# A change to a kernel

A Trainium2 kernel in Tile for eight cores. Each change is traced through the code before it is run; then its result is given, and at the end why.

## The inputs

From the reference program:

~~~python
kernel_name = 'mk_perceiver_d1_seqx_r2_7d2ef6'
~~~

The reference program's inputs, by name, type and shape, before any split over the cores:

~~~text
x: bfloat16 [8, 64, 512]
ctx_768: bfloat16 [8, 1601, 384]
L0_xattn_Wq: bfloat16 [512, 512]
L0_xattn_bq: bfloat16 [512]
L0_xattn_Wk: bfloat16 [512, 384]
L0_xattn_bk: bfloat16 [512]
L0_xattn_Wv: bfloat16 [512, 384]
L0_xattn_bv: bfloat16 [512]
L0_xattn_Wo: bfloat16 [512, 512]
L0_xattn_bo: bfloat16 [512]
L0_attn_Wq: bfloat16 [512, 512]
L0_attn_bq: bfloat16 [512]
L0_attn_Wk: bfloat16 [512, 512]
L0_attn_bk: bfloat16 [512]
L0_attn_Wv: bfloat16 [512, 512]
L0_attn_bv: bfloat16 [512]
L0_attn_Wo: bfloat16 [512, 512]
L0_attn_bo: bfloat16 [512]
L0_ffn_Wg: bfloat16 [8, 512]
L0_ffn_We: bfloat16 [8, 512, 512]
L0_ffn_be: bfloat16 [8, 512]
~~~

## The kernel

This version passes the check below.

~~~python
import concourse.bass as bass
import concourse.tile as tile
from concourse import mybir
from concourse.masks import make_identity
BF = mybir.dt.bfloat16
F32 = mybir.dt.float32
I32 = mybir.dt.int32
A = mybir.AluOpType
AF = mybir.ActivationFunctionType
PE = mybir.EngineType.PE
AX = mybir.AxisListType
NKV, D, T = 1601, 512, 64
SCALE = 1.0 / float(32.0 ** 0.5)
NT = 13
REM = NKV - 128 * (NT - 1)
CH = [0, 256, 768, 1280, NKV]
CORES = ("core_a", "core_b", "hbm")
def input_shard_spec():
    return {"x": (CORES, None, None), "ctx_768": (CORES, None, None)}
def msz(jt):
    return 128 if jt < NT - 1 else REM
def kernel(tc, ins, outs):
    nc = tc.nc
    out = outs[0]
    x, ctx = ins["x"], ins["ctx_768"]
    mm = nc.tensor.matmul
    def acc(o, l, r, start=False, stop=False):
        mm(o, l, r, start=start, stop=stop, skip_group_check=True)
    with (
        tc.sbuf_pool(name="const", bufs=1) as cp,
        tc.sbuf_pool(name="small", bufs=2) as sp,
        tc.sbuf_pool(name="pt", bufs=3) as ptp,
        tc.psum_pool(name="psO", bufs=1) as psO,
        tc.psum_pool(name="psK", bufs=2) as psK,
    ):
        nc.scalar.preload_act_table_set("natural_log_exp_and_others")
        warm = cp.tile([128, 512], BF, name="warm")
        nc.vector.memset(warm[:], 0.0)
        xP = cp.tile([128, 256], BF, name="xP")
        for h in range(2):
            nc.scalar.dma_start(out=xP[64 * h:64 * h + 64, :], in_=x[0, :, 256 * h:256 * h + 256])
        rows = cp.tile([1, 2, 512], BF, name="rows")
        nc.scalar.dma_start(out=rows[0:1, 0, :], in_=ins["L0_xattn_bk"][:].unsqueeze(0))
        bqr = cp.tile([128, 256], BF, name="bqr")
        nc.vector.memset(bqr[:], 0.0)
        nc.scalar.dma_start(out=bqr[0:2, :], in_=ins["L0_xattn_bq"][:].rearrange("(h c) -> h c", h=2))
        wkT = cp.tile([128, 3, 512], BF, name="wkT")
        wvT = cp.tile([128, 3, 512], BF, name="wvT")
        wqT = cp.tile([128, 4, 512], BF, name="wqT")
        ctxT = cp.tile([128, 3, 1616], BF, name="ctxT")
        nc.sync.dma_start_transpose(out=wkT[:], in_=ins["L0_xattn_Wk"][:, :])
        def ctx_load(c):
            hi = min(CH[c + 1], 1600)
            nc.sync.dma_start_transpose(out=ctxT[:, :, CH[c]:hi], in_=ctx[0, CH[c]:hi, :])
        ctx_load(0)
        ctx_load(1)
        nc.sync.dma_start_transpose(out=wqT[:], in_=ins["L0_xattn_Wq"][:, :])
        nc.sync.dma_start_transpose(out=wvT[:], in_=ins["L0_xattn_Wv"][:, :])
        ctx_load(2)
        ctx_load(3)
        w = {}
        for k in ["L0_xattn_Wo", "L0_attn_Wk", "L0_attn_Wv", "L0_attn_Wq", "L0_attn_Wo"]:
            w[k] = cp.tile([128, 4, 512], BF, name=k)
            nc.sync.dma_start_transpose(out=w[k][:], in_=ins[k][:, :])
        weT = []
        for e in range(8):
            t = cp.tile([128, 4, 512], BF, name=f"weT{e}")
            nc.sync.dma_start_transpose(out=t[:], in_=ins["L0_ffn_We"][e, :, :])
            weT.append(t)
        ident = cp.tile([128, 128], BF, name="ident")
        make_identity(nc, ident[:])
        sel = cp.tile([128, 2, 64], BF, name="sel")
        nc.gpsimd.tensor_tensor(sel[:], ident[:, 0:2].unsqueeze(2).broadcast_to([128, 2, 64]),
                                ident[:, 2:3].unsqueeze(2).broadcast_to([128, 2, 64]), op=A.add)
        ones = cp.tile([128, 128], BF, name="ones")
        nc.vector.memset(ones[:], 1.0)
        eps = cp.tile([128, 1], F32, name="eps")
        nc.vector.memset(eps[:], 1e-5)
        mone = cp.tile([128, 1], F32, name="mone")
        nc.vector.memset(mone[:], -1.0)
        ez = cp.tile([128, 1], F32, name="ez")
        nc.vector.memset(ez[:], 1e-6)
        prow = cp.tile([128, 4, 256], BF, name="prow")
        nc.vector.memset(prow[:], 0.0)
        nc.vector.memset(prow[0:3, 1, :], 1.0)
        rowq = cp.tile([2, 512], BF, name="rowq")
        nc.vector.memset(rowq[:], 1.0)
        be = cp.tile([128, 8, 256], BF, name="be")
        nc.gpsimd.memset(be[:], 0.0)
        wg = cp.tile([8, 512], BF, name="wg")
        nc.gpsimd.dma_start(out=rows[0:1, 1, :], in_=ins["L0_xattn_bv"][:].unsqueeze(0))
        with nc.allow_non_contiguous_dma("one row of ctx"):
            for k in range(3):
                nc.gpsimd.dma_start(
                    out=ctxT[:, k, 1600:1601],
                    in_=ctx[0, 1600:1601, 128 * k:128 * k + 128].rearrange("o p -> p o"),
                )
        V = cp.tile([128, NT, 16, 33], BF, name="V")
        nc.gpsimd.memset(V[:, :, :, 32:33], 1.0)
        for i, k in enumerate(["L0_xattn_bo", "L0_attn_bk", "L0_attn_bv", "L0_attn_bo"]):
            nc.gpsimd.dma_start(out=prow[0:2, i, :], in_=ins[k][:].rearrange("(h c) -> h c", h=2))
        nc.gpsimd.dma_start(out=rowq[0:1, :], in_=ins["L0_attn_bq"][:].unsqueeze(0))
        nc.gpsimd.dma_start(out=be[0:2], in_=ins["L0_ffn_be"][:, :].rearrange("e (h c) -> h e c", h=2))
        nc.gpsimd.dma_start(out=wg[:], in_=ins["L0_ffn_Wg"][:, :])
        vo = cp.tile([128, 8, 2, 32], BF, name="vo")
        nc.gpsimd.memset(vo[:, :, 1, :], 1.0)
        KT = cp.tile([128, 4, NKV], BF, name="KT")
        qT = cp.tile([128, 4, 64], BF, name="qT")
        bT = cp.tile([128, 2, 4], F32, name="bT")
        wgT = cp.tile([128, 4, 8], BF, name="wgT")
        fin = cp.tile([128, 256], BF, name="fin")
        flag = cp.tile([1, 1], I32, name="flag")
        def filler(dst, n, cols=128):
            for _ in range(n):
                acc(dst, warm[:, 0:128], warm[:, 0:cols], start=True, stop=True)
        def layer_norm(src, split=False, mid=None):
            st = sp.tile([128, 2, 6], F32, name="st")
            nc.vector.bn_stats(st[:, 0, :], src)
            nc.vector.tensor_copy(st[0:64, 1, :], st[64:128, 0, :])
            nc.vector.tensor_copy(st[64:128, 1, :], st[0:64, 0, :])
            mv = sp.tile([128, 2], F32, name="mv")
            nc.vector.bn_aggr(mv[:], st[:])
            rs = sp.tile([128, 1], F32, name="rs")
            nc.scalar.activation(rs[:], mv[:, 1:2], AF.Ln, bias=eps[:], scale=1.0)
            nc.scalar.activation(rs[:], rs[:], AF.Exp, scale=-0.5)
            xc = sp.tile([128, 256], F32, name="xc")
            nc.vector.tensor_scalar(xc[:], src, mv[:, 0:1], None, op0=A.subtract)
            if mid is not None:
                mid()
            xn = sp.tile([128, 256], BF, name="xn")
            nc.vector.tensor_scalar_mul(xn[:], xc[:], rs[:])
            if not split:
                return xn
            xl = sp.tile([128, 256], BF, name="xl")
            nc.vector.scalar_tensor_tensor(xl[:], xc[:], rs[:], xn[:], op0=A.mult, op1=A.subtract)
            return xn, xl
        def transpose_x(xn, pool=None, tag="kp", eng=None):
            tp = (pool or psK).tile([128, 2, 2, 64], BF, name=tag)
            for c in range(2):
                nc.tensor.transpose(tp[:, c, :, :], xn[:, 128 * c:128 * c + 128], ident[:])
            xT = sp.tile([128, 2, 2, 64], BF, name="xT")
            (eng or nc.vector.tensor_copy)(xT[:], tp[:])
            return [xT[:, kt % 2, kt // 2, :] for kt in range(4)]
        def kproj(c, m):
            n = CH[c + 1] - CH[c]
            ps = psK.tile([128, 512], F32, name="kp")
            for k in range(3):
                mm(ps[:, 0:n], wkT[:, k, 128 * m:128 * m + 128], ctxT[:, k, CH[c]:CH[c + 1]], start=(k == 0), stop=(k == 2))
            nc.vector.tensor_scalar_add(KT[:, m, CH[c]:CH[c + 1]], ps[:, 0:n], bT[:, 0, m:m + 1])
        def vproj(jt, eng=nc.vector.tensor_copy):
            n = msz(jt)
            ps = psK.tile([128, 512], F32, name="kp")
            for k in range(3):
                mm(ps[0:n, :], ctxT[:, k, 128 * jt:128 * jt + n], wvT[:, k, :], start=(k == 0), stop=(k == 2))
            eng(V[0:n, jt, :, 0:32], ps[0:n, :].rearrange("p (h d) -> p h d", d=32))
        PT = {}
        def scores(g, pool):
            jts = [jt for jt in (2 * g, 2 * g + 1) if jt < NT]
            s = pool.tile([128, 4, 2, 256], F32, name="s")
            p = ptp.tile([128, 2, 4, 256], BF, name="p")
            for half, jt in enumerate(jts):
                n = msz(jt)
                for m in range(4):
                    for b in range(4):
                        mm(s[0:n, b, half, 64 * m:64 * m + 64], KT[32 * b:32 * b + 32, m, 128 * jt:128 * jt + n],
                           qT[32 * b:32 * b + 32, m, :], start=True, stop=True, tile_position=(32 * b, 0))
                PT[jt] = p[0:n, half]
            for half, jt in enumerate(jts):
                n = msz(jt)
                step = 256 if jt < NT - 1 else 128
                for c in range(0, 256, step):
                    nc.scalar.activation(p[0:n, half, :, c:c + step], s[0:n, :, half, c:c + step], AF.Exp, scale=SCALE)
        def pv(O, jt, t, lhs=None, pairs=range(4)):
            n = msz(jt)
            for b in pairs:
                l = PT[jt][:, b, 128 * t:128 * t + 128] if lhs is None else lhs
                acc(O[t][:, 66 * b:66 * b + 66], l,
                    V[0:n, jt, :, :].rearrange("p (t a b) d -> p t b a d", t=2, a=2)[:, t, b],
                    start=(jt == 0 and b == 0), stop=(jt == NT - 1))
        def tail(O, psY, check):
            R = psK.tile([128, 256], F32, name="kp")
            acc(R[:], ident[:], xP[:], start=True)
            acc(R[:], sel[:], prow[:, 0, :])
            woT = w["L0_xattn_Wo"]
            rden = sp.tile([128, 2, 4], F32, name="rden")
            sc = psY.tile([128, 512], F32, name="y3")
            filler(sc[:, 0:128], 7)
            on, oT = {}, {}
            Ov = [O[t][:, 0:264].rearrange("p (b c) -> p b c", c=66) for t in range(2)]
            for t in range(2):
                nc.vector.reciprocal(rden[:, t, :], Ov[t][:, :, 32])
            for t in range(2):
                on[t] = sp.tile([128, 4, 32], BF, name="on")
                for a in range(2):
                    sl = slice(64 * a, 64 * a + 64)
                    nc.vector.tensor_tensor(on[t][sl], Ov[t][sl, :, 33 * a:33 * a + 32],
                                            rden[sl, t].unsqueeze(2).broadcast_to([64, 4, 32]), op=A.mult)
            for t in range(2):
                otp = psY.tile([128, 2, 64], BF, name=f"y{t}")
                nc.tensor.transpose(otp[:], on[t][:], ident[:])
                filler(sc[:, 0:128], 4 if t == 0 else 3)
                oT[t] = sp.tile([128, 2, 64], BF, name="oT")
                nc.vector.tensor_tensor(oT[t][:], otp[:], bT[:, 1, 2 * t:2 * t + 2].unsqueeze(2).broadcast_to([128, 2, 64]), op=A.add)
            for t in range(2):
                for a in range(2):
                    for h in range(2):
                        acc(R[64 * h:64 * h + 64, :], oT[t][:, a, :], woT[:, 2 * t + a, 256 * h:256 * h + 256], stop=(t + a == 2))
            if check:
                ok = sp.tile([128, 2, 8], F32, name="ok")
                okb = sp.tile([128, 8], BF, name="okb")
                dv = rden[:].rearrange("p t b -> p (t b)")
                nc.gpsimd.tensor_scalar(ok[:, 0], dv, 1e-20, None, op0=A.is_ge)
                nc.gpsimd.tensor_scalar(ok[:, 1], dv, 1e20, None, op0=A.is_le)
                nc.gpsimd.tensor_tensor(okb[:], ok[:, 0], ok[:, 1], op=A.mult)
            Kp = psO.tile([128, 256], F32, name="O0")
            Vp = psO.tile([128, 256], F32, name="O1")
            Qp = psY.tile([128, 256], F32, name="y2")
            acc(Kp[:], sel[:], prow[:, 1, :], start=True)
            acc(Vp[:], sel[:], prow[:, 2, :], start=True)
            for g in range(4):
                acc(Qp[:, 64 * g:64 * g + 64], rowq[0:2, 128 * g:128 * g + 128], ones[0:2, 0:64], start=(g == 0))
            filler(sc[:, 0:128], 20)
            xT = transpose_x(layer_norm(R[:]))
            acc(R[:], sel[:], prow[:, 3, :])
            wq2, wk2, wv2, wo2 = (w["L0_attn_" + k] for k in ("Wq", "Wk", "Wv", "Wo"))
            for k in range(4):
                for h in range(2):
                    acc(Kp[64 * h:64 * h + 64, :], xT[k], wk2[:, k, 256 * h:256 * h + 256], stop=(k == 3))
            for k in range(4):
                for h in range(2):
                    acc(Vp[64 * h:64 * h + 64, :], xT[k], wv2[:, k, 256 * h:256 * h + 256], stop=(k == 3))
            for g in range(4):
                for k in range(4):
                    acc(Qp[:, 64 * g:64 * g + 64], wq2[:, k, 128 * g:128 * g + 128], xT[k], stop=(k == 3))
            ek = sp.tile([128, 256], F32, name="ek")
            eq = sp.tile([128, 256], F32, name="eq")
            phk = sp.tile([128, 256], BF, name="phk")
            phq = sp.tile([128, 256], BF, name="phq")
            nc.scalar.activation(ek[:], Kp[:], AF.Exp, bias=mone[:], scale=1.0)
            nc.scalar.copy(vo[:, :, 0, :], Vp[:].rearrange("p (g e) -> p g e", e=32))
            nc.vector.scalar_tensor_tensor(phk[:], ek[:], 1.0, Kp[:], op0=A.min, op1=A.max)
            nc.scalar.activation(eq[:], Qp[:], AF.Exp, bias=mone[:], scale=1.0)
            kv = [psY.tile([128, 2, 64], F32, name=f"y{h}") for h in range(2)]
            for g in range(2):
                for b in range(4):
                    for h in range(2):
                        mm(kv[h][32 * b:32 * b + 32, g, :], phk[64 * h:64 * h + 64, 128 * g + 32 * b:128 * g + 32 * b + 32],
                           vo[64 * h:64 * h + 64, 4 * g + b, :, :], start=True, stop=True, tile_position=(64 * h, 32 * b))
            kvs = [sp.tile([128, 2, 64], BF, name=f"kvs{h}") for h in range(2)]
            nc.scalar.copy(kvs[0][:], kv[0][:])
            nc.vector.tensor_copy(kvs[1][:], kv[1][:])
            nc.vector.scalar_tensor_tensor(phq[:], eq[:], 1.0, Qp[:], op0=A.min, op1=A.max)
            filler(sc[:, 0:128], 8)
            dnp = psO.tile([128, 256], F32, name="O0")
            nmp = psO.tile([128, 256], F32, name="O1")
            for n, dst in ((1, dnp), (0, nmp)):
                for g in range(4):
                    for b in range(4):
                        sl = slice(32 * b, 32 * b + 32)
                        mm(dst[sl, 64 * g:64 * g + 64], kvs[g // 2][sl, g % 2, 32 * n:32 * n + 32],
                           phq[sl, 64 * g:64 * g + 64], start=True, stop=True, tile_position=(32 * b, 32 * b))
            if check:
                okp = psY.tile([1, 8], F32, name="y0")
                mm(okp[:], ones[:, 0:1], okb[:], start=True, stop=True)
            dn = sp.tile([128, 256], F32, name="dn")
            nc.scalar.activation(dn[:], dnp[:], AF.Ln, bias=ez[:], scale=1.0)
            nc.scalar.activation(dn[:], dn[:], AF.Exp, scale=-1.0)
            o2 = sp.tile([128, 256], BF, name="o2")
            nc.vector.tensor_tensor(o2[:], nmp[:], dn[:], op=A.mult)
            if check:
                nc.vector.tensor_reduce(flag[:], okp[:], axis=AX.X, op=A.min)
            filler(sc[:, 0:128], 20)
            for k in range(4):
                for h in range(2):
                    acc(R[64 * h:64 * h + 64, :], o2[:, 64 * k:64 * k + 64], wo2[:, k, 256 * h:256 * h + 256], stop=(k == 3))
            Y = {}
            def bank(es, pool, tag):
                yt = pool.tile([128, len(es), 256], F32, name=tag)
                acc(yt[:], sel[:], be[:, es[0]:es[-1] + 1, :], start=True)
                for q, e in enumerate(es):
                    Y[e] = yt[:, q, :]
            bank([0, 1], psY, "y0")
            bank([2, 3], psY, "y1")
            bank([4], psY, "y2")
            bank([6], psY, "y3")
            sc2 = psO.tile([128, 512], F32, name="O0")
            good = nc.values_load(flag[0:1, 0:1], min_val=0, max_val=128) if check else None
            filler(sc2[:, 0:128], 15)
            xn, xl = layer_norm(R[:], split=True)
            x2 = sp.tile([128, 256], F32, name="x2")
            nc.scalar.copy(x2[:], R[:])
            bank([5], psK, "kp")
            xT = transpose_x(xn, eng=nc.scalar.copy)
            filler(sc2[:, 0:128], 3)
            xlT = transpose_x(xl, psO, "O1")
            G = psO.tile([128, 8], F32, name="O0")
            def gate(l, first, last):
                for k in range(4):
                    for h in range(2):
                        acc(G[64 * h:64 * h + 64, :], l[k], wgT[:, k, :], start=(first and k == 0), stop=(last and k == 3))
            def expert(e, ks=range(4)):
                for k in ks:
                    for h in range(2):
                        acc(Y[e][64 * h:64 * h + 64, :], xT[k], weT[e][:, k, 256 * h:256 * h + 256], stop=(k == 3))
            gate(xT, True, False)
            expert(0, [0, 1])
            gate(xlT, False, True)
            expert(0, [2, 3])
            for e in range(1, 8):
                if e == 2:
                    bank([7], psO, "O1")
                expert(e)
            mx = sp.tile([128, 8], F32, name="mx")
            nc.vector.max(mx[:], G[:])
            nm = sp.tile([128, 1], F32, name="nm")
            nc.vector.tensor_scalar_mul(nm[:], mx[:, 0:1], -1.0)
            lg = sp.tile([128, 8], F32, name="lg")
            nc.vector.tensor_copy(lg[:], G[:])
            pe_ = sp.tile([128, 8], F32, name="pe_")
            nc.scalar.activation(pe_[:], G[:], AF.Exp, bias=nm[:], scale=1.0)
            cw = sp.tile([128, 8], F32, name="cw")
            d2 = sp.tile([128, 1], F32, name="d2")
            nc.vector.scalar_tensor_tensor(cw[:], lg[:], mx[:, 1:2], pe_[:], op0=A.is_ge, op1=A.mult, accum_out=d2[:])
            nc.vector.reciprocal(d2[:], d2[:])
            nc.vector.tensor_scalar_mul(cw[:], cw[:], d2[:])
            tm = {}
            for e in (2, 3, 4):
                tm[e] = sp.tile([128, 256], F32, name=f"tm{e}")
                nc.scalar.activation(tm[e][:], Y[e], AF.Copy, scale=cw[:, e:e + 1])
            nc.gpsimd.tensor_tensor(tm[2][:], tm[2][:], tm[3][:], op=A.add)
            nc.gpsimd.tensor_tensor(tm[2][:], tm[2][:], tm[4][:], op=A.add)
            for e in (0, 1, 5, 6, 2, 7):
                if e == 2:
                    nc.vector.tensor_tensor(x2[:], x2[:], tm[2][:], op=A.add)
                else:
                    nc.vector.scalar_tensor_tensor((fin if e == 7 else x2)[:], Y[e], cw[:, e:e + 1], x2[:], op0=A.mult, op1=A.add)
            return good
        def exact(O, psY):
            for t in range(2):
                for b in range(4):
                    mx4 = sp.tile([128, 4], F32, name="mx4")
                    nmx = sp.tile([128, 1], F32, name="nmx")
                    pn = sp.tile([128, 1616], BF, name="pn")
                    pt2 = sp.tile([128, NT, 128], BF, name="pt2")
                    ch = []
                    for c in range(4):
                        n = min(512, NKV - 512 * c)
                        st = psY.tile([128, 512], F32, name=f"y{c}")
                        for a in range(2):
                            mm(st[64 * a:64 * a + 64, 0:n], qT[32 * b:32 * b + 32, 2 * t + a, :],
                               KT[32 * b:32 * b + 32, 2 * t + a, 512 * c:512 * c + n], start=True, stop=True, tile_position=(32 * b, 64 * a))
                        nc.vector.tensor_reduce(mx4[:, c:c + 1], st[:, 0:n], axis=AX.X, op=A.max)
                        ch.append((st, n))
                    nc.vector.tensor_reduce(nmx[:], mx4[:], axis=AX.X, op=A.max)
                    nc.vector.tensor_scalar_mul(nmx[:], nmx[:], -SCALE)
                    for c, (st, n) in enumerate(ch):
                        nc.scalar.activation(pn[:, 512 * c:512 * c + n], st[:, 0:n], AF.Exp, bias=nmx[:], scale=SCALE)
                    for g in range(0, NT, 4):
                        ptp2 = psK.tile([128, 4, 128], BF, name="kp")
                        for jt in range(g, min(g + 4, NT)):
                            nc.tensor.transpose(ptp2[0:msz(jt), jt - g, :], pn[:, 128 * jt:128 * jt + msz(jt)], ident[:])
                        for jt in range(g, min(g + 4, NT)):
                            nc.vector.tensor_copy(pt2[0:msz(jt), jt, :], ptp2[0:msz(jt), jt - g, :])
                    for jt in range(NT):
                        pv(O, jt, t, pt2[0:msz(jt), jt, :], [b])
        with tc.manual_schedule(engines={PE, mybir.EngineType.DVE, mybir.EngineType.Activation}):
            with tc.psum_pool(name="psS", bufs=1) as psS:
                scr = psO.tile([128, 512], F32, name="O0")
                filler(scr[:], 9, 512)
                bps = psO.tile([128, 4], F32, name="O1")
                def key_bias():
                    for m in range(4):
                        mm(bps[:, m:m + 1], rows[0:1, 0, 128 * m:128 * m + 128], ones[0:1, 0:1], start=True, stop=True)
                    nc.vector.tensor_copy(bT[:, 0, :], bps[:])
                xn = layer_norm(xP[:], mid=key_bias)
                for m in range(4):
                    kproj(0, m)
                xT = transpose_x(xn, psO, "O1")
                for m in range(4):
                    kproj(1, m)
                qp = psO.tile([128, 256], F32, name="O0")
                acc(qp[:], sel[:], bqr[:], start=True)
                for kt in range(4):
                    for h in range(2):
                        acc(qp[64 * h:64 * h + 64, :], xT[kt], wqT[:, kt, 256 * h:256 * h + 256], stop=(kt == 3))
                qs = sp.tile([128, 256], BF, name="qs")
                nc.scalar.copy(qs[:], qp[:])
                vproj(0)
                qtp = psO.tile([128, 2, 2, 64], BF, name="O1")
                for c in range(2):
                    nc.tensor.transpose(qtp[:, c, :, :], qs[:, 128 * c:128 * c + 128], ident[:])
                nc.scalar.copy(qT[:].rearrange("p (h c) s -> p c h s", h=2), qtp[:])
                vproj(1)
                bp2 = psO.tile([128, 4], F32, name="O1")
                for m in range(4):
                    mm(bp2[:, m:m + 1], rows[0:1, 1, 128 * m:128 * m + 128], ones[0:1, 0:1], start=True, stop=True)
                nc.vector.tensor_copy(bT[:, 1, :], bp2[:])
                wgp = psO.tile([128, 4, 8], BF, name="O0")
                for k in range(4):
                    nc.tensor.transpose(wgp[:, k, :], wg[:, 128 * k:128 * k + 128], ident[0:8, 0:8])
                nc.vector.tensor_copy(wgT[:], wgp[:])
                scores(0, psS)
                O = [psO.tile([128, 512], F32, name=f"O{t}") for t in range(2)]
                def run(*steps):
                    for st in steps:
                        if st[0] == "k":
                            kproj(st[1], st[2])
                        elif st[0] == "v":
                            vproj(st[1])
                        elif st[0] == "a":
                            vproj(st[1], nc.scalar.copy)
                        elif st[0] == "s":
                            scores(st[1], psS)
                        else:
                            for t in (range(2) if st[0] == "p" else [int(st[0])]):
                                for jt in st[1:]:
                                    pv(O, jt, t)
                run(("v", 2), ("k", 2, 0), ("a", 3),
                    ("s", 1), ("k", 2, 1), ("v", 4), ("p", 0, 1),
                    ("s", 2), ("k", 2, 2), ("v", 5), ("p", 2, 3), ("k", 2, 3), ("a", 6),
                    ("s", 3), ("k", 3, 0), ("v", 7), ("p", 4, 5), ("k", 3, 1),
                    ("s", 4), ("v", 8), ("k", 3, 2), ("p", 6, 7), ("k", 3, 3), ("v", 9),
                    ("s", 5), ("v", 10), ("0", 8, 9), ("v", 11),
                    ("s", 6), ("v", 12), ("1", 8, 9), ("0", 10, 11), ("1", 10, 11), ("0", 12), ("1", 12))
            with tc.psum_pool(name="psY", bufs=1) as psY:
                good = tail(O, psY, True)
                with tc.If(good < 128):
                    O = [psO.tile([128, 512], F32, name=f"O{t}") for t in range(2)]
                    exact(O, psY)
                    tail(O, psY, False)
        every = [cp.tile([128, 8, 256], BF, name=f"every{q}") for q in range(4)]
        part = [slice(32 * q, 32 * q + 32) for q in range(4)]
        with tc.collective(replica_groups=[list(range(8))], shared_outs=[every[q][part[q]] for q in range(4)], sems=4) as cc:
            inc = [cc.remote_dma_broadcast_einops(every[q][part[q]], fin[part[q]], remote_sem=cc.sems[q],
                                                  repeat="R p f -> S p R f") for q in range(4)]
            for q in range(4):
                cc.wait_inc(cc.sems[q], inc[q], acquire=[every[q][part[q]]])
        for q in range(4):
            h, r = q // 2, 32 * (q % 2)
            eng = nc.scalar if q % 2 else nc.sync
            eng.dma_start(out=out[:, r:r + 32, 256 * h:256 * h + 256].rearrange("b s c -> s b c"), in_=every[q][part[q]])
~~~

## The check

Each version is built for the chip and then run in the instruction-level simulator with its race detector on. The run must end, and the outputs must be finite and agree with the reference within bounds. A version can fail by a data race, a semaphore race, a deadlock, NaN or inf, wrong values, a read of memory that it has not written, or a refusal by the build. The simulator fills memory that was never written with NaN and refuses most reads of bytes that still belong to an earlier tile. Tile gives a tile its slot at its first write; tiles of one tag take their slots in the order in which the code first writes them, while other ready work may be reordered; a deadlock over slots is found when the kernel is built.

## Change 1, to the kernel above

~~~diff
--- before.py
+++ after.py
@@ -141,12 +141,16 @@
             xT = sp.tile([128, 2, 2, 64], BF, name="xT")
             (eng or nc.vector.tensor_copy)(xT[:], tp[:])
             return [xT[:, kt % 2, kt // 2, :] for kt in range(4)]
-        def kproj(c, m):
+        def kproj(c, m, act=False):
             n = CH[c + 1] - CH[c]
             ps = psK.tile([128, 512], F32, name="kp")
             for k in range(3):
                 mm(ps[:, 0:n], wkT[:, k, 128 * m:128 * m + 128], ctxT[:, k, CH[c]:CH[c + 1]], start=(k == 0), stop=(k == 2))
-            nc.vector.tensor_scalar_add(KT[:, m, CH[c]:CH[c + 1]], ps[:, 0:n], bT[:, 0, m:m + 1])
+            dst = KT[:, m, CH[c]:CH[c + 1]]
+            if act:
+                nc.scalar.activation(dst, ps[:, 0:n], AF.Identity, bias=bT[:, 0, m:m + 1], scale=1.0)
+            else:
+                nc.vector.tensor_scalar_add(dst, ps[:, 0:n], bT[:, 0, m:m + 1])
         def vproj(jt, eng=nc.vector.tensor_copy):
             n = msz(jt)
             ps = psK.tile([128, 512], F32, name="kp")
@@ -374,10 +378,10 @@
                     nc.vector.tensor_copy(bT[:, 0, :], bps[:])
                 xn = layer_norm(xP[:], mid=key_bias)
                 for m in range(4):
-                    kproj(0, m)
+                    kproj(0, m, m % 2 == 1)
                 xT = transpose_x(xn, psO, "O1")
                 for m in range(4):
-                    kproj(1, m)
+                    kproj(1, m, m % 2 == 1)
                 qp = psO.tile([128, 256], F32, name="O0")
                 acc(qp[:], sel[:], bqr[:], start=True)
                 for kt in range(4):
@@ -419,9 +423,9 @@
                     ("s", 1), ("k", 2, 1), ("v", 4), ("p", 0, 1),
                     ("s", 2), ("k", 2, 2), ("v", 5), ("p", 2, 3), ("k", 2, 3), ("a", 6),
                     ("s", 3), ("k", 3, 0), ("v", 7), ("p", 4, 5), ("k", 3, 1),
-                    ("s", 4), ("v", 8), ("k", 3, 2), ("p", 6, 7), ("k", 3, 3), ("v", 9),
-                    ("s", 5), ("v", 10), ("0", 8, 9), ("v", 11),
-                    ("s", 6), ("v", 12), ("1", 8, 9), ("0", 10, 11), ("1", 10, 11), ("0", 12), ("1", 12))
+                    ("s", 4), ("v", 8), ("k", 3, 2), ("p", 6, 7), ("v", 9),
+                    ("s", 5), ("k", 3, 3), ("v", 10), ("v", 11),
+                    ("s", 6), ("v", 12), ("p", 8, 9), ("p", 10, 11), ("p", 12))
             with tc.psum_pool(name="psY", bufs=1) as psY:
                 good = tail(O, psY, True)
                 with tc.If(good < 128):
~~~

### Trace

1. The diff, in order.
 - `kproj` gains `act=False`. Its evacuation of the `kp` PSUM tile into `KT[:, m, CH[c]:CH[c + 1]]` is either a ScalarE `activation(... AF.Identity, bias=bT[:, 0, m:m + 1])` or the former VectorE add.
 - `kproj(0, m)` and `kproj(1, m)` pass `m % 2 == 1`, so m = 1 and 3 go to ScalarE. Touched: tag `kp` (2 slots), `KT`, `bT`.
 - The last three lines of `run(...)` change. `("k", 3, 3)` moves from before `("s", 5)` to after it, and the `pv` steps for tiles 8 to 12 move after `("s", 6)`. Touched: `KT`, tag `p` (3 slots), tag `s` (1 slot), `O0`, `O1`, tag `kp`.

2. Is the new ScalarE evacuation legal? Its input is fp32 PSUM, its output is bf16 SBUF, and its bias is a [128, 1] fp32 slice of `bT`. The Trainium skill's ScalarE page gives `func(scale * in + bias)` with a per-partition pointer bias, and lets ScalarE read PSUM and write SBUF. It also says cheap functions such as identity appear in every table set as filler, so `natural_log_exp_and_others` serves it. The arithmetic equals that of the add, with fp32 inside and a bf16 result. This closes on operands and values.

3. Who writes `bT[:, 0, :]` before the first ScalarE read? `key_bias` runs as `mid` inside `layer_norm(xP[:], mid=key_bias)` and ends with `nc.vector.tensor_copy(bT[:, 0, :], bps[:])`. `kproj(0, 1, True)` comes later in the code, so its bias read is a dependency that Tile records across the two engines. On ScalarE, the Ln and Exp of `rs` stand before it and need only `mv` and `eps`. Nothing they wait for lies behind the new activation, so no cycle arises there.

4. Slots of `kp` in the first hunk's trips: kproj(0,0) takes one slot and VectorE frees it; kproj(0,1) takes the other and ScalarE frees it; kproj(0,2) and kproj(0,3) then take the two slots again. The four trips of chunk 1 repeat that. A VectorE read and a ScalarE read now may run at once, but on different `kp` tiles; two live PSUM tiles never share a bank. On VectorE, `xn` and then the `xT` copy stand around these adds as before. On ScalarE, the activations of chunk 1 precede `nc.scalar.copy(qs[:], qp[:])`, whose matmuls come later on PE. The order is the same on every queue, so this closes.

5. Slots of `p` after the reordering. `ptp` has `bufs=3`, and the `pv` steps here finish with the groups in order, so in effect group g takes slot g % 3. Groups 4, 5 and 6 take slots 1, 2 and 0.
 - g = 4 reuses the slot of g = 1 (tiles 2, 3), whose `("p", 2, 3)` stands well before.
 - g = 5 reuses g = 2 (tiles 4, 5), done by `("p", 4, 5)`, before `("s", 4)`.
 - g = 6 reuses g = 3 (tiles 6, 7), done by `("p", 6, 7)`, before `("s", 5)`.
 Does the postponed `("p", 8, 9)` deadlock? At `("s", 6)` the live groups are 4, 5 and 6, which fill three slots exactly; none needs a fourth. `PT[8]` to `PT[12]` are all still valid at their reads. No deadlock comes from this tag.

6. The `s` tag has one slot of [128, 4, 2, 256] fp32, 8 KiB or four banks. scores(5) waits for the Exp of group 4, and scores(6) for the Exp of group 5; these follow only PE work already issued. The `V` tiles read by the late `pv` steps are written by `("v", 8)`, `("v", 9)`, `("v", 10)`, `("v", 11)` and `("v", 12)`, all before `("p", 8, 9)`. Accumulation: `start=(jt == 0 and b == 0)` and `stop=(jt == NT - 1)`; for each t the order of tiles is still 8, 9, 10, 11, 12. Interleaving the t loop changes nothing, since `O0` and `O1` are separate banks.

7. The moved `("k", 3, 3)`: which columns of `KT` does it write, and who reads them first? `CH = [0, 256, 768, 1280, NKV]`, so chunk 3 is columns 1280 to 1600. `kproj(3, 3)` writes `KT[:, 3, 1280:1601]`, and no other instruction writes those bytes: there is no memset of `KT`, and the other `kproj` calls cover other chunks or other m.

8. The readers are the score matmuls: `KT[32 * b:32 * b + 32, m, 128 * jt:128 * jt + n]` with m from 0 to 3.
 - scores(4): tiles 8 and 9, columns 1024 to 1279. That is chunk 2, written by `("k", 2, 0)` to `("k", 2, 3)` earlier. Fine.
 - scores(5): tiles 10 and 11, columns 1280 to 1535, inside chunk 3. For m = 0, `("k", 3, 0)` stands after `("s", 3)`; for m = 1, `("k", 3, 1)` precedes `("s", 4)`; for m = 2, `("k", 3, 2)` precedes `("p", 6, 7)`. For m = 3 the new line is `("s", 5), ("k", 3, 3), ...`, so the write comes after the read.
 - scores(6): tile 12, columns 1536 to 1600. It follows `("k", 3, 3)`. Fine.

9. Can scheduling move the write ahead of the read? Tile builds dependencies from the order of the code, so the later `tensor_scalar_add` into `KT[:, 3, 1280:1601]` becomes a write after a read of scores(5) and is held behind it. PE and VectorE are also in `manual_schedule`, which keeps the code's order. At jt = 10, m = 3, b = 0, the matmul therefore takes `KT[0:32, 3, 1280:1408]` as stationary operand while these bytes are unwritten. `KT` is made once, in the `const` pool, and `kproj(3, 3)` runs only once, so no earlier trip filled it.

10. Could the `exact` branch mask this? It starts only after `tail`, and the faulty read happens before. The read of never-written bytes is met on every schedule; NaN in `s`, in `p` and in `O` would be its consequence.

11. Weighing: the ScalarE evacuation, the `p` slots and the accumulation all close. The remaining fault is certain: scores(5) reads head group m = 3 of chunk 3 before `kproj(3, 3)` writes it. The forecast is a read of memory that was never written, with NaN as its downstream form if the read itself were let through.

Verdict before the run: it reads memory that it has not written, or goes out of bounds (chance of passing: 2 in 100).

### Result

The version read memory that it had not written, or went out of bounds.

~~~text
concourse.bass_interp.WorkerFailure: Worker process crashed during simulation: 1 (exit code 1), 2 (exit code 1), 3 (exit code 1), 4 (exit code 1), 5 (exit code 1), 6 (exit code 1), 7 (exit code 1), 8 (exit code 1)
Worker 1 raised RuntimeError: Attempt to read data for sbuf tensor KT_195 (id: 39) accessed memory that's uninitialized
(The other workers' errors are in this exception's `raised`, and on stderr.)
~~~

## Trying a fix

Steps 8 and 9 already found this fault: `scores(5)` reads `KT[0:32, 3, 1280:1408]` at jt = 10, m = 3, before the moved `("k", 3, 3)` writes `KT[:, 3, 1280:1601]`. The message's uninitialized SBUF tensor `KT_195` (id 39), named by worker 1, is that `KT`.

~~~diff
--- before.py
+++ after.py
@@ -424,6 +424,6 @@
                     ("s", 2), ("k", 2, 2), ("v", 5), ("p", 2, 3), ("k", 2, 3), ("a", 6),
                     ("s", 3), ("k", 3, 0), ("v", 7), ("p", 4, 5), ("k", 3, 1),
-                    ("s", 4), ("v", 8), ("k", 3, 2), ("p", 6, 7), ("v", 9),
-                    ("s", 5), ("k", 3, 3), ("v", 10), ("v", 11),
+                    ("s", 4), ("v", 8), ("k", 3, 2), ("p", 6, 7), ("k", 3, 3), ("v", 9),
+                    ("s", 5), ("v", 10), ("v", 11),
                     ("s", 6), ("v", 12), ("p", 8, 9), ("p", 10, 11), ("p", 12))
             with tc.psum_pool(name="psY", bufs=1) as psY:
~~~

All four `kproj(3, m)` now precede `("s", 5)`, so every column read by groups 5 and 6 is written. The ScalarE evacuations and the late `pv` steps stay. Groups 4, 5 and 6 fill the three `p` slots exactly, and the V tiles are written before their reads. The remaining risk is a hidden fault in the `AF.Identity` activation, its table or its support in the simulator, or in an unforeseen slot wait; both look small. Chance of passing: 91 in 100.

The patched version passed the check.

The pass confirms that the unwritten read is gone with the ScalarE evacuation and the regrouped `pv` steps kept, though the patched version was not run on a chip. The patch cures the fault by putting the write ahead of its first reader. It gives up one part of the change, the place of `("k", 3, 3)` behind `("s", 5)`. The read needs only that the step stands ahead of `("s", 5)`; the place ahead of `("v", 9)` is the one it had before the change.

## Why change 1 failed

Tile orders accesses as the code issues them, so a write issued after a read is held behind it and cannot supply it; the check's statement refuses the unwritten read. Before the change, `("k", 3, 3)` stood ahead of `("s", 5)`, and that place in the list was the only protection.

On a chip the matmul would take whatever bytes lay in that SBUF slice as keys, so scores of tiles 10 and 11 for m = 3 would be wrong (not run).

The trace in hindsight. The forecast was right. Step 8 decided it, by setting the columns of tiles 10 and 11 against the late `("k", 3, 3)`; step 9 closed the escape by reordering.

Steps 1 and 4 are false in part. Step 1 says that the `pv` steps for tiles 8 to 12 move after `("s", 6)`; only `("0", 8, 9)` crosses it, as the other steps for these tiles already stood after `("s", 6)` and were only regrouped. Step 4 says "The order is the same on every queue", but the evacuations of `kproj` for m = 1 and 3 in chunks 0 and 1 left the VectorE queue and joined ScalarE's, so those two orders changed. Its closure still holds, since the new ScalarE work waits only on earlier matmuls and `bT`.

The patched version keeps the ScalarE evacuation and the new order of the `pv` steps and passes, which bears out steps 2 to 6 on values, slots and the absence of a deadlock.

To carry over. When a step that fills one slice of a shared buffer is moved later in a hand-ordered list, compute the columns of every reader left in front of it, for each index value, against the columns that step alone writes.
